# A change to a kernel

A Trainium2 kernel in raw Bass. Each change is traced through the code before it is run; then its result is given, and at the end why.

## The inputs

The reference program's inputs, by name, type and shape:

~~~text
x: float32 [16, 64, 128]
ctx_1024: float32 [16, 1601, 128]
mask_BxS2_bk0: bool [16, 1601]
L0_xattn_Wq: float32 [128, 1024]
L0_xattn_Wkv: float32 [128, 2048]
L0_xattn_Wo: float32 [1024, 128]
L0_xattn_ln1_w: float32 [128]
L0_xattn_ln1_b: float32 [128]
L0_xattn_ln2_w: float32 [128]
L0_xattn_ln2_b: float32 [128]
L0_attn_norm_w: float32 [128]
L0_attn_norm_b: float32 [128]
L0_attn_W_in: float32 [128, 256]
L0_attn_W_gate: float32 [128, 256]
L0_attn_W_dt: float32 [256, 256]
L0_attn_b_dt: float32 [256]
L0_attn_W_B: float32 [256, 16]
L0_attn_W_C: float32 [256, 16]
L0_attn_A_log: float32 [256, 16]
L0_attn_W_out: float32 [256, 128]
L0_ffn_g1: float32 [128]
L0_ffn_g2: float32 [128]
L0_ffn_Wq: float32 [128, 128]
L0_ffn_Wkc: float32 [32, 128]
L0_ffn_Wvc: float32 [32, 128]
L0_ffn_Wo: float32 [128, 128]
L0_ffn_Wr: float32 [8, 128]
L0_ffn_expert_bias: float32 [8]
L0_ffn_sW1: float32 [128, 128]
L0_ffn_sW2: float32 [128, 128]
L0_ffn_sW3: float32 [128, 128]
L0_ffn_eW1: float32 [8, 128, 128]
L0_ffn_eW2: float32 [8, 128, 128]
L0_ffn_eW3: float32 [8, 128, 128]
L1_xattn_g1: float32 [128]
L1_xattn_b1: float32 [128]
L1_xattn_g2: float32 [128]
L1_xattn_b2: float32 [128]
L1_xattn_Wq: float32 [128, 1024]
L1_xattn_Wkv: float32 [128, 2048]
L1_xattn_Wout: float32 [1024, 128]
L1_attn_in_proj_w: float32 [512, 128]
L1_attn_conv_w: float32 [256, 1, 4]
L1_attn_conv_b: float32 [256]
L1_attn_A_log: float32 [4]
L1_attn_dt_w: float32 [4, 256]
L1_attn_dt_b: float32 [4]
L1_attn_B_w: float32 [256, 256]
L1_attn_C_w: float32 [256, 256]
L1_attn_D: float32 [4]
L1_attn_ln_w: float32 [256]
L1_attn_ln_b: float32 [256]
L1_attn_out_proj_w: float32 [128, 256]
L1_ffn_w_gate: float32 [352, 128]
L1_ffn_w_up: float32 [352, 128]
L1_ffn_w_down: float32 [128, 352]
~~~

## The kernel

This version passes the check below. Parts that the changes do not touch are left out, as marked.

~~~python
from contextlib import ExitStack
import numpy as np
import concourse.bass as bass
from concourse import mybir
F32 = mybir.dt.float32
F16 = mybir.dt.float16
BF16 = mybir.dt.bfloat16
U8 = mybir.dt.uint8
U32 = mybir.dt.uint32
I32 = mybir.dt.int32
ALU = mybir.AluOpType
ACT = mybir.ActivationFunctionType
AX = mybir.AxisListType
P = 128
B, L, D = 16, 64, 128
TOK = B * L
NT = TOK // P
PAIRS = B // 2
S = 1601
# ... lines 20 to 32 left out
    def __init__(self, eng, sem, base=0):
        self.eng, self.sem, self.base, self.n = eng, sem, base, 0
    def mark(self, ins):
        self.n += 1
        return ins.then_inc(self.sem, 1)
    def wait(self):
        self.eng.wait_ge(self.sem, self.base + self.n)
    def link(self, ins):
        self.mark(ins)
        self.wait()
# ... lines 43 to 59 left out
    ident, fold = glob["ident"], glob["fold"]
    made = glob["sem"](f"{name}_made")
# ... lines 62 to 72 left out
def cross_attention(nc, glob, name, ctx_dram, mask_dram, w_dram):
    masked = mask_dram is not None
    ident, fold, xres = glob["ident"], glob["fold"], glob["xres"]
    with ExitStack() as st:
        def sb(n, shape, dt=F32):
            return st.enter_context(nc.sbuf_tensor(f"{name}_{n}", shape, dt))
        def sem(n):
            return glob["sem"](f"{name}_{n}")
        psum = st.enter_context(nc.psum_tensor(f"{name}_psum", [P, 8, 512], F32))
# ... lines 82 to 86 left out
        vec = sb("vec", [P, 4])
        w1, b1, w2, b2 = (vec[:, k:k + 1] for k in range(4))
# ... lines 89 to 137 left out
        with ExitStack() as pre:
            def tmp(n, shape, dt=F32):
                return pre.enter_context(nc.sbuf_tensor(f"{name}_{n}", shape, dt))
# ... lines 141 to 282 left out
def attention_loop(nc, glob, name, st, sb, sem, psum, held, mask_dram, load_raw, raw, context, context_stats, context_normal):
    ident, xres = glob["ident"], glob["xres"]
# ... lines 285 to 288 left out
    NC_ = HL // P
# ... lines 290 to 344 left out
    def items(par, first, last, pre=False):
# ... lines 346 to 384 left out
        def ready(self, item, bank=1):
            return 2 * (base_items(self.i, self.par, self.first, 0) + self.index[item]) + 1 + bank
        def free(self, item, bank=1):
# ... lines 388 to 393 left out
        def ready(self, item, bank=1):
# ... lines 395 to 417 left out
        at, w = a * 1024 + 512 * bank, min(4, KT - 8 * a - 4 * bank) * P
        return x[:, at:at + w], aux[:, 512 * bank:512 * bank + w]
    def queries_part(a, bank, aux, q, k):
        src = aux[:, 512 * bank:512 * bank + 512].rearrange("p (c h k l) -> p c h k l", h=2, k=2, l=L)[:, :, :, k, :]
# ... lines 422 to 476 left out
            def scores(u, par, half, b, i):
                j, chunks = u // 2, slice((u % 2) * NC_ // 2, (u % 2 + 1) * NC_ // 2)
                if u == 0:
                    pe.wait_ge(shift_in, (b + 1) * 16)
                if u == 2 * KT and par == 0:
                    pe.wait_ge(pair_ready, i + 1)
                s = 1 if j == KT else 0
                k_hi, k_lo = (latTp[0][:, :], latTp[1][:, :]) if s else (
                    xT_hi[par][:, j * P:(j + 1) * P], xT_lo[par][:, j * P:(j + 1) * P])
                if not (isinstance(half, int) and half + u < RING):
                    pe.wait_ge(p_lo_ready, half + u - RING + 1)
                out = score[u % RING].rearrange("p (c k) -> p c k", k=P)
                pe.matmul(out, k_hi, q_hi[s][par][:, chunks, :], start=True, stop=False)
                pe.matmul(out, k_hi, q_lo[s][par][:, chunks, :], start=False, stop=False)
                pe.matmul(out, k_lo, q_hi[s][par][:, chunks, :], start=False, stop=True).then_inc(s_ready, 1)
# ... lines 492 to 763 left out
            def project(a, at, ready, pair, used=None):
                steps = Steps(v, out_steps, pair * OUT_STEPS + 2 * a)
                v.wait_ge(aux_ready, ready)
                if a == 0 and used is not None:
                    v.wait_ge(later_q_used, used)
                if a == 0 and not (isinstance(pair, int) and pair == 0):
                    v.wait_ge(sum_steps, pair * SUM_STEPS)
                heads = out_heads(a)
                for g in range(0, len(heads), 3):
                    hs = heads[g:g + 3]
                    src = at[:, 512 * (g // 3):512 * (g // 3) + (D + 1) * len(hs)].rearrange("p (h d) -> p h d", d=D + 1)
                    steps.mark(v.reciprocal(rec[:, hs[0]:hs[0] + len(hs)], src[:, :, D]))
                steps.wait()
                for g in range(0, len(heads), 3):
                    hs = heads[g:g + 3]
                    src = at[:, 512 * (g // 3):512 * (g // 3) + (D + 1) * len(hs)].rearrange("p (h d) -> p h d", d=D + 1)
                    r = rec[:, hs[0]:hs[0] + len(hs)].unsqueeze(2).to_broadcast([P, len(hs), D])
                    ins = v.tensor_tensor(prod[:, hs[0]:hs[0] + len(hs), :], src[:, :, 0:D], r, ALU.mult)
                ins.then_inc(aux_free, 2)
# ... lines 783 to 820 left out
def selective_scan(nc, glob, w):
    name, ident, xres = "ssm", glob["ident"], glob["xres"]
    DI, N = 256, 16
    KH = DI // P
    with ExitStack() as st:
        def sb(n, shape, dt=F32):
            return st.enter_context(nc.sbuf_tensor(f"{name}_{n}", shape, dt))
        def sem(n):
            return glob["sem"](f"{name}_{n}")
        psum = st.enter_context(nc.psum_tensor(f"{name}_psum", [P, 8, 512], F32))
        slot = [psum[:, 2 * k:2 * k + 2, :].rearrange("p a b -> p (a b)") for k in range(4)]
        vec, b_dt = sb("vec", [P, 2]), sb("b_dt", [P, KH])
# ... lines 833 to 835 left out
        stats, mv = sb("stats", [P, NT, 6]), sb("mv", [P, NT, 2])
        r1, r2, rt, rv = (sb(n, [P, NT]) for n in ("r1", "r2", "rt", "rv"))
# ... lines 838 to 840 left out
        pick = sb("pick", [3 * 2 * N, 2 * N, P], BF16)
# ... lines 842 to 848 left out
        weights_in, steps_v, norm_ready, turned, xnT_ready = (sem(n) for n in ("weights_in", "steps_v", "norm_ready", "turned", "xnT_ready"))
        z_made, z_ready, gate_made, gate_ready = (sem(n) for n in ("z_made", "z_ready", "gate_made", "gate_ready"))
        dt_made, dt_in_ready, dt_ready, bc_made, bc_high, bc_ready = (sem(n) for n in ("dt_made", "dt_in_ready", "dt_ready", "bc_made", "bc_high", "bc_ready"))
        pick_ready, A_ready, soft_steps = sem("pick_ready"), sem("A_ready"), sem("soft_steps")
        b_ready, c_ready, c_copied, decay_ready, drive_ready, state_ready, read_ready, summed = (
            sem(n) for n in ("b_ready", "c_ready", "c_copied", "decay_ready", "drive_ready", "state_ready", "read_ready", "summed"))
        gated, out_made, res_ready = sem("gated"), sem("out_made"), sem("res_ready")
# ... lines 856 to 867 left out
        with nc.Block() as block:
# ... lines 869 to 881 left out
            def _(pool):
                pool.memset(pick[:, :, :], 0.0).then_inc(pick_ready, 1)
                for g in range(3):
                    pool.wait_ge(pick_ready, g + 1)
                    pool.affine_select(out=pick[:, :, :], in_=pick[:, :, :], compare_op=ALU.not_equal, fill=1.0, base=-2 * N * g,
                                       pattern=[[-1, 2 * N], [0, P]], channel_multiplier=1).then_inc(pick_ready, 1)
# ... lines 888 to 898 left out
            def _(pe):
# ... lines 900 to 905 left out
                def product(dst, parts, made):
                    for c in range(2):
                        cols = slice(c * 512, c * 512 + 512)
                        for n, (a, b) in enumerate(parts):
                            ins = pe.matmul(dst[:, cols], a, b[:, cols], start=n == 0, stop=n == len(parts) - 1)
                    ins.then_inc(made, 1)
# ... lines 912 to 925 left out
                def rows(o):
                    for dst, at, made in ((b_row, 0, b_ready), (c_psum, N, c_ready)):
# ... lines 928 to 931 left out
                        for c in range(2):
                            cols = slice(c * 512, c * 512 + 512)
# ... lines 934 to 936 left out
                def sums(s, q, start, stop):
                    for k in range(KH):
                        pe.wait_ge(read_ready, s * KH + k + 1)
                        for c in range(2):
                            cols = slice(c * 512, c * 512 + 512)
# ... lines 942 to 990 left out
            def _(v):
# ... lines 992 to 994 left out
                for x, r in ((xn, r2), (u, r1)):
                    for t in range(NT):
                        ins = v.tensor_scalar(x[:, t, :], xres[:, t, :], mv[:, t, 0:1], r[:, t:t + 1], ALU.subtract, ALU.mult)
                    ins.then_inc(norm_ready, 1)
# ... lines 999 to 1009 left out
                for k in range(KH):
# ... lines 1011 to 1015 left out
                    v.memset(dtx[k][:, :].rearrange("p (b l) -> p b l", l=L)[:, :, 0:1], 1e30).then_inc(dt_ready, 1)
                def body(o):
# ... lines 1018 to 1022 left out
                    for k in range(KH):
# ... lines 1024 to 1027 left out
                        v.tensor_tensor_scan(state[o.q][k][:, :], decay[o.q][k][:, :], drive[k][:, :], 0.0, ALU.mult, ALU.add).then_inc(state_ready, 1)
# ... lines 1029 to 1034 left out
                v.wait_ge(out_made, 1)
                v.wait_ge(res_ready, 1)
                res = xres[:, :, :].rearrange("p t d -> p (t d)")
                steps.link(v.tensor_tensor(res, res, slot[2], ALU.add))
def expert_block(nc, glob, w):
    name, ident, xres = "moe", glob["ident"], glob["xres"]
    NE, TOP, NH, DK = 8, 2, 4, 32
    Q, K4, VR, O, UP, GATED, DOWN = 0, 1, 2, 3, 4, 4 + 1 + NE, 4 + 2 * (1 + NE)
# ... lines 1043 to 1048 stand in the diff
        def sem(n):
            return glob["sem"](f"{name}_{n}")
        psum = st.enter_context(nc.psum_tensor(f"{name}_psum", [P, 8, 512], F32))
        slot = [psum[:, 2 * k:2 * k + 2, :].rearrange("p a b -> p (a b)") for k in range(4)]
        W, WT = sb("W", [P, NW, D]), sb("WT", [P, NW, D])
        vec, bias_r = sb("vec", [P, 2]), sb("bias_r", [P, NE])
        stats, mv = sb("stats", [P, NT, 6]), sb("mv", [P, NT, 2])
# ... lines 1056 to 1099 stand in the diff
                sp.dma_start(bias_r[:, :], w["expert_bias"].rearrange("(o e) -> o e", o=1).to_broadcast([P, NE])).then_inc(bias_in, 16)
# ... lines 1101 to 1298 stand in the diff
                steps.link(v.tensor_tensor(rv[:, :], mean, mean, ALU.mult))
                steps.link(v.scalar_tensor_tensor(rv[:, :], rv[:, :], RMS_EPS, var, ALU.add, ALU.add))
                rsqrt(v, steps, r1[:, :], rv[:, :], rt[:, :])
                for t in range(NT):
# ... lines 1303 to 1314 stand in the diff
                steps.link(v.tensor_reduce(col[2][:, :], rw[:, :, :], AX.X, ALU.add))
                steps.link(v.reciprocal(col[2][:, :], col[2][:, :]))
                steps.link(v.tensor_tensor(rw[:, :, :], rw[:, :, :], col[2][:, :].unsqueeze(2).to_broadcast(wide), ALU.mult))
                for t in range(NT):
                    steps.mark(v.max(best[:, t, :], rw[:, t, :]))
                steps.wait()
                for t in range(NT):
                    steps.mark(v.max_index(place[:, t, :], best[:, t, :], rw[:, t, :]))
                v.tensor_tensor(col[0][:, :], best[:, :, 1], best[:, :, 0], ALU.subtract).then_inc(top_less, 1)
                steps.wait()
                steps.link(v.tensor_copy(placef[:, :, :], place[:, :, 0:TOP]))
                for k in range(TOP):
                    steps.mark(v.tensor_tensor(eq[k][:, :, :], numberf[:, :].unsqueeze(1).to_broadcast(wide),
                                               placef[:, :, k:k + 1].to_broadcast(wide), ALU.is_equal))
                v.wait_ge(top_exp, 1)
                steps.link(v.tensor_scalar(col[2][:, :], col[1][:, :], 1.0, None, ALU.add))
                steps.link(v.reciprocal(col[2][:, :], col[2][:, :]))
                steps.link(v.tensor_tensor(col[3][:, :], col[1][:, :], col[2][:, :], ALU.mult))
# ... lines 1333 to 1357 stand in the diff
        r = slice(32 * g, 32 * g + 32)
        steps.mark(v.tensor_tensor(rest[r, :], src[r, :], parts[r, :], ALU.subtract))
    steps.wait()
    for g in (1, 2):
        r = slice(32 * g, 32 * g + 32)
        ins = steps.mark(v.tensor_copy(parts[r, :], rest[r, :]))
    steps.wait()
    r = slice(64, 96)
    steps.link(v.tensor_tensor(rest[r, :], rest[r, :], parts[r, :], ALU.subtract))
    v.tensor_copy(parts[r, :], rest[r, :]).then_inc(ready, 1)
def state_space_block(nc, glob, w):
    name, ident, xres = "ssd", glob["ident"], glob["xres"]
    DI, NH, DC = 256, 4, 4
    KH = DI // P
    IN, OUT, BW, CW = 0, 4, 6, 10
    NW = 14
    DW = NW * P
    PR = NT // 2
    with ExitStack() as st:
        def sb(n, shape, dt=F32):
            return st.enter_context(nc.sbuf_tensor(f"{name}_{n}", shape, dt))
        def sem(n):
            return glob["sem"](f"{name}_{n}")
        psum = st.enter_context(nc.psum_tensor(f"{name}_psum", [P, 8, 512], F32))
        slot = [psum[:, 2 * k:2 * k + 2, :].rearrange("p a b -> p (a b)") for k in range(4)]
        W, WT, dtw, dtwT = sb("W", [P, NW, P]), sb("WT", [P, NW, P]), sb("dtw", [NH, DI]), sb("dtwT", [P, KH, NH])
# ... lines 1384 to 1386 left out
        until, after, unseen = sb("until", [P, P]), sb("after", [P, P]), sb("unseen", [P, P])
        stats, mv = sb("stats", [P, NT, 6]), sb("mv", [P, NT, 2])
        r1, rt, rv = (sb(n, [P, NT]) for n in ("r1", "rt", "rv"))
# ... lines 1390 to 1399 left out
        (matrices_in, vectors_in, steps_v, steps_p, masks_ready, norm_ready, wt_made, wt_ready, turned, uT_ready, x_made, z_made, conv_steps,
         conv_ready, xs_ready, zs_ready, b_made, c_made, bc_ready_a, bc_ready_v, dt_made, dneg_ready, dt_exp, dt_ln, A_exp) = (
            sem(n) for n in ("matrices_in", "vectors_in", "steps_v", "steps_p", "masks_ready", "norm_ready", "wt_made", "wt_ready", "turned", "uT_ready", "x_made",
# ... lines 1403 to 1412 left out
        with nc.Block() as block:
# ... lines 1414 to 1443 left out
            def _(pe):
# ... lines 1445 to 1457 left out
                def product(dst, parts, made):
                    for c in range(2):
                        cols = slice(c * 512, c * 512 + 512)
                        for n, (a, b) in enumerate(parts):
                            ins = pe.matmul(dst[:, cols], a, b[:, cols], start=n == 0, stop=n == len(parts) - 1)
                    ins.then_inc(made, 1)
# ... lines 1464 to 1500 left out
                def pairs(n):
# ... lines 1502 to 1505 left out
                    for t in range(2):
                        cols = slice((2 * n + t) * P, (2 * n + t + 1) * P)
# ... lines 1508 to 1657 left out
    steps.link(v.tensor_reduce(scale, x, AX.X, ALU.max, apply_absolute_value=True))
# ... lines 1659 to 1667 left out
def fp4_block(nc, glob, w):
    name, ident, xres = "fp4", glob["ident"], glob["xres"]
    I, BLOCK = 352, 16
    IT = -(-I // P)
    REST = I - (IT - 1) * P
    width = [P] * (IT - 1) + [REST]
    GROUPS = 4
    GT = NT // GROUPS
    WB = (2 * IT * D + I) // BLOCK
    HB = GT * I // BLOCK
    DOWN = 2 * IT * D
    with ExitStack() as st:
        def sb(n, shape, dt=F32):
            return st.enter_context(nc.sbuf_tensor(f"{name}_{n}", shape, dt))
        def sem(n):
            return glob["sem"](f"{name}_{n}")
        psum = st.enter_context(nc.psum_tensor(f"{name}_psum", [P, 8, 512], F32))
        slot = [psum[:, 2 * k:2 * k + 2, :].rearrange("p a b -> p (a b)") for k in range(4)]
# ... lines 1686 to 1688 left out
        stats, mv = sb("stats", [P, NT, 6]), sb("mv", [P, NT, 2])
        r1, rt, rv = (sb(n, [P, NT]) for n in ("r1", "rt", "rv"))
        big, xn = sb("big", [P, max(WB, HB), BLOCK]), sb("xn", [P, max(WB, HB), BLOCK])
        scale, rinv = sb("scale", [P, max(WB, HB)]), sb("rinv", [P, max(WB, HB)])
# ... lines 1693 to 1699 left out
        with nc.Block() as block:
# ... lines 1701 to 1714 left out
            def _(pe):
# ... lines 1716 to 1744 left out
                def product(t):
                    pe.wait_ge(hT_ready, t + 1)
                    for k in range(IT):
                        ins = pe.matmul(slot[3][:, t * P:(t + 1) * P], hT[t % 2][0:width[k], k, :], downT[0:width[k], k, :],
                                        start=k == 0, stop=k == IT - 1)
                    ins.then_inc(out_made, 1)
# ... lines 1751 to 1780 left out
            def _(v):
                steps = Steps(v, steps_v)
                def fp4(x):
                    blocks = x.shape[1]
# ... lines 1785 to 1790 left out
                steps.wait()
# ... lines 1792 to 1794 left out
                v.wait_ge(zeroed, 1)
                fp4(Wall[:, :].rearrange("p (b k) -> p b k", k=BLOCK)).then_inc(wq_ready, 1)
                for t in range(NT):
                    v.wait_ge(gate_ready, t + 1)
                    v.wait_ge(up_made, t + 1)
                    v.tensor_tensor(h[:, t, :], act_gate[t % 2][:, :], psum[:, 2 * (t % 2) + 1, 0:I], ALU.mult).then_inc(h_ready, 1)
                    if t % GT == GT - 1:
                        v.wait_ge(h_ready, t + 1)
                        fp4(h[:, t - GT + 1:t + 1, :].rearrange("p t (b k) -> p (t b) k", k=BLOCK)).then_inc(hq_ready, 1)
                v.wait_ge(out_made, NT)
                res = xres[:, :, :].rearrange("p t d -> p (t d)")
                steps.link(v.tensor_tensor(res, res, slot[3], ALU.add))
def perceiver(nc, ins, out):
    with ExitStack() as ctx:
        taken = []
        glob = {"sem": lambda n: taken.append(nc.alloc_semaphore(n)) or taken[-1]}
        for n, shape in (("ident", [P, P]), ("fold", [P, P]), ("xres", [P, NT, D])):
            glob[n] = ctx.enter_context(nc.sbuf_tensor(n, shape, F32))
        xres = glob["xres"]
        x_in, x_out = glob["sem"]("x_in"), glob["sem"]("x_out")
        def weights(prefix):
            return {n[len(prefix):]: a for n, a in ins.items() if n.startswith(prefix)}
        def end_stage():
            nc.clear_and_free_semaphores(taken)
            nc.all_engine_barrier()
            taken.clear()
        with nc.Block() as block:
            @block.sync
            def _(sp):
                sp.dma_start(xres[:, :, :], ins["x"].rearrange("b l d -> (b l) d").rearrange("(t p) d -> p t d", p=P)).then_inc(x_in, 16)
                sp.wait_ge(x_in, 16)
        constants(nc, glob, "const")
        end_stage()
        w = weights("L0_xattn_")
        cross_attention(nc, glob, "x0", ins["ctx_1024"], None,
                        {"Wq": w["Wq"], "Wkv": w["Wkv"], "Wo": w["Wo"], "w1": w["ln1_w"], "b1": w["ln1_b"], "w2": w["ln2_w"], "b2": w["ln2_b"]})
        end_stage()
        selective_scan(nc, glob, weights("L0_attn_"))
        end_stage()
        expert_block(nc, glob, weights("L0_ffn_"))
        end_stage()
        w = weights("L1_xattn_")
        cross_attention(nc, glob, "x1", ins["ctx_1024"], ins["mask_BxS2_bk0"],
                        {"Wq": w["Wq"], "Wkv": w["Wkv"], "Wo": w["Wout"], "w1": w["g1"], "b1": w["b1"], "w2": w["g2"], "b2": w["b2"]})
        end_stage()
        state_space_block(nc, glob, weights("L1_attn_"))
        end_stage()
        fp4_block(nc, glob, weights("L1_ffn_"))
        end_stage()
        with nc.Block() as block:
            @block.sync
            def _(sp):
                sp.dma_start(out.rearrange("b l d -> (b l) d").rearrange("(t p) d -> p t d", p=P), xres[:, :, :]).then_inc(x_out, 16)
                sp.wait_ge(x_out, 16)
def kernel(**inputs):
    import concourse.bacc as bacc
    from concourse.bass_utils import run_bass_kernel_spmd
    nc = bacc.Bacc("TRN2", target_bir_lowering=False, num_devices=1)
    arrays, ins = {}, {}
    for name, a in inputs.items():
        a = np.ascontiguousarray(a)
        arrays[f"in_{name}"] = a
        ins[name] = nc.dram_tensor(f"in_{name}", a.shape, mybir.dt.from_np(a.dtype), kind="ExternalInput").ap()
# ... lines 1858 to 1861 left out
~~~

## The check

Each version is built for the chip and then run in the instruction-level simulator with its race detector on. The run must end, and the outputs must be finite and agree with the reference within bounds. A version can fail by a data race, a semaphore race, a deadlock, NaN or inf, wrong values, a read of memory that it has not written, or a refusal by the build. The simulator fills memory that was never written with NaN and refuses most reads of bytes that still belong to an earlier tile.

## Change 1, to the kernel above

~~~diff
--- before.py
+++ after.py
@@ -1043,6 +1043,8 @@
     NW = 4 + 3 * (1 + NE)
     GT = 4
     GROUPS = NT // GT
+    WR = DK + NE
+    WT_ITEMS = [range(0, UP)] + [range(k, min(k + 8, NW)) for k in range(UP, NW, 8)]
     with ExitStack() as st:
         def sb(n, shape, dt=F32):
             return st.enter_context(nc.sbuf_tensor(f"{name}_{n}", shape, dt))
@@ -1056,44 +1058,42 @@
         r1, r2, rt, rv = (sb(n, [P, NT]) for n in ("r1", "r2", "rt", "rv"))
         u, nx, xf = sb("u", [P, NT, D]), sb("nx", [P, NT, D]), sb("xf", [P, NT, D])
         nxT, qT, k4T, xfT = (sb(n, [P, TOK]) for n in ("nxT", "qT", "k4T", "xfT"))
-        vals = sb("vals", [P, NT, DK])
-        mxs, sums = ([sb(f"{n}{g}", [P, NH * GT]) for g in range(GROUPS)] for n in ("mxs", "sums"))
-        less = [sb(f"less{g}", [P, NH * GT, L]) for g in range(GROUPS)]
-        probs = [sb(f"probs{g}", [P, NH * GT, P]) for g in range(GROUPS)]
-        probsT = sb("probsT", [P, NH * GT, P])
-        heads_out, heads_outT = sb("heads_out", [P, GT * D]), sb("heads_outT", [P, GT * D])
+        vals = sb("vals", [P, NT, 2, DK])
+        mxs, sums = ([sb(f"{n}{g}", [P, GT, NH]) for g in range(GROUPS)] for n in ("mxs", "sums"))
+        less, probs = ([sb(f"{n}{g}", [P, GT, NH, L]) for g in range(GROUPS)] for n in ("less", "probs"))
+        probsT = [sb(f"probsT{g}", [P, GT, NH // 2, P]) for g in range(GROUPS)]
+        heads_outT = [sb(f"heads_outT{g}", [P, GT * P]) for g in range(GROUPS)]
         lg, rw = sb("lg", [P, NT, NE]), sb("rw", [P, NT, NE])
         col = [sb(f"col{k}", [P, NT]) for k in range(4)]
         best, place = sb("best", [P, NT, 8]), sb("place", [P, NT, 8], U32)
         placef, eq = sb("placef", [P, NT, TOP]), [sb(f"eq{k}", [P, NT, NE]) for k in range(TOP)]
         number, numberf = sb("number", [P, NE], I32), sb("numberf", [P, NE])
-        comb3 = sb("comb3", [P, NT, 96])
-        pick, comb, comb_rest = sb("pick", [96, NE, P], BF16), sb("comb", [96, TOK], BF16), sb("comb_rest", [96, TOK])
+        comb = sb("comb", [P, NT, NE])
         act_a = [sb(f"act_a{k}", [P, TOK]) for k in range(2)]
         hid = [sb(f"hid{k}", [P, TOK]) for k in range(2)]
-        outT = sb("outT", [P, TOK])
-        (zeroed, heads_in, up_in, gated_in, down_in, bias_in, steps_v, norm_ready, turned, wt_made, wt_act, wt_dve, nxT_ready, qkv_made, qkv_ready) = (
-            sem(n) for n in ("zeroed", "heads_in", "up_in", "gated_in", "down_in", "bias_in", "steps_v", "norm_ready", "turned", "wt_made", "wt_act", "wt_dve", "nxT_ready", "qkv_made", "qkv_ready"))
-        (s_made, less_ready, exp_ready, probs_ready, pT_made, pT_ready, ho_made, ho_ready, hoT_made, hoT_ready, o_made, x1_ready) = (
-            sem(n) for n in ("s_made", "less_ready", "exp_ready", "probs_ready", "pT_made", "pT_ready", "ho_made", "ho_ready", "hoT_made", "hoT_ready", "o_made", "x1_ready"))
-        (xf_ready, xf_turned, xfT_ready, lg_made, rw_less, rw_exp, top_less, top_exp, comb_ready, comb_made, comb_high, parts_ready) = (
-            sem(n) for n in ("xf_ready", "xf_turned", "xfT_ready", "lg_made", "rw_less", "rw_exp", "top_less", "top_exp", "comb_ready", "comb_made", "comb_high", "parts_ready"))
-        (up_made, gated_made, cb_made, silu_ready, mixed, hid_ready, out_made, outT_ready, out_turned, pick_ready, res_ready) = (
-            sem(n) for n in ("up_made", "gated_made", "cb_made", "silu_ready", "mixed", "hid_ready", "out_made", "outT_ready", "out_turned", "pick_ready", "res_ready"))
-        def wt_item(n):
-            return range(8 * n, min(8 * n + 8, NW))
+        (counted, heads_in, up_in, gated_in, down_in, bias_in, steps_v, norm_ready, turned, wt_made, wt_ready, nxT_ready) = (
+            sem(n) for n in ("counted", "heads_in", "up_in", "gated_in", "down_in", "bias_in", "steps_v", "norm_ready", "turned", "wt_made", "wt_ready", "nxT_ready"))
+        (q_made, k_made, v_made, q_ready, k_ready, v_ready, s_made, less_ready, exp_ready, probs_ready, pT_made, pT_ready, ho_made, ho_ready, o_made, x1_ready) = (
+            sem(n) for n in ("q_made", "k_made", "v_made", "q_ready", "k_ready", "v_ready", "s_made", "less_ready", "exp_ready", "probs_ready",
+                             "pT_made", "pT_ready", "ho_made", "ho_ready", "o_made", "x1_ready"))
+        pT_ready_v = sem("pT_ready_v")
+        (xf_ready, xf_turned, xfT_ready, lg_made, lg_read, rw_less, rw_exp, top_less, top_exp, comb_ready) = (
+            sem(n) for n in ("xf_ready", "xf_turned", "xfT_ready", "lg_made", "lg_read", "rw_less", "rw_exp", "top_less", "top_exp", "comb_ready"))
+        (up_made, gated_made, silu_ready, hid_ready, down_made, added, res_ready) = (
+            sem(n) for n in ("up_made", "gated_made", "silu_ready", "hid_ready", "down_made", "added", "res_ready"))
+        def scores(g):
+            return psum[:, 0:NH, g * GT * L:(g + 1) * GT * L].rearrange("p h (t c) -> p t h c", c=L)
         with nc.Block() as block:
             @block.sync
             def _(sp):
-                sp.wait_ge(zeroed, 1)
-                for k, n in enumerate(("g1", "g2")):
-                    sp.dma_start(vec[:, k:k + 1], w[n].rearrange("(d o) -> d o", o=1)).then_inc(heads_in, 16)
                 sp.dma_start(W[:, Q, :], w["Wq"]).then_inc(heads_in, 16)
                 for h in range(NH):
                     sp.dma_start(W[DK * h:DK * h + DK, K4, :], w["Wkc"]).then_inc(heads_in, 16)
                 sp.dma_start(W[0:DK, VR, :], w["Wvc"]).then_inc(heads_in, 16)
-                sp.dma_start(W[DK:DK + NE, VR, :], w["Wr"]).then_inc(heads_in, 16)
+                sp.dma_start(W[DK:WR, VR, :], w["Wr"]).then_inc(heads_in, 16)
                 sp.dma_start(W[:, O, :], w["Wo"]).then_inc(heads_in, 16)
+                for k, n in enumerate(("g1", "g2")):
+                    sp.dma_start(vec[:, k:k + 1], w[n].rearrange("(d o) -> d o", o=1)).then_inc(heads_in, 16)
                 for at, s, e, loaded in ((UP, "sW1", "eW1", up_in), (GATED, "sW3", "eW3", gated_in), (DOWN, "sW2", "eW2", down_in)):
                     sp.dma_start(W[:, at, :], w[s]).then_inc(loaded, 16)
                     sp.dma_start(W[:, at + 1:at + 1 + NE, :], w[e].rearrange("e f d -> f e d")).then_inc(loaded, 16)
@@ -1101,198 +1101,180 @@
             HEADS_IN = 16 * (2 + 1 + NH + 3)
             @block.gpsimd
             def _(pool):
-                pool.memset(W[:, VR, :], 0.0).then_inc(zeroed, 1)
-                pool.memset(comb3[:, :, :], 0.0)
-                for g in range(GROUPS):
-                    ins = pool.memset(probs[g][:, :, :], 0.0)
-                ins.then_inc(zeroed, 1)
-                pool.iota(number[:, :], pattern=[[1, NE]], base=0, channel_multiplier=0).then_inc(zeroed, 1)
-                pool.memset(pick[:, :, :], 0.0).then_inc(pick_ready, 1)
-                for g in range(3):
-                    pool.wait_ge(pick_ready, g + 1)
-                    pool.affine_select(out=pick[:, :, :], in_=pick[:, :, :], compare_op=ALU.not_equal, fill=1.0, base=-32 * g,
-                                       pattern=[[-1, NE], [0, P]], channel_multiplier=1).then_inc(pick_ready, 1)
+                pool.iota(number[:, :], pattern=[[1, NE]], base=0, channel_multiplier=0).then_inc(counted, 1)
                 pool.wait_ge(x1_ready, GROUPS)
                 pool.tensor_tensor(xres[:, :, :], xres[:, :, :], u[:, :, :], ALU.add).then_inc(res_ready, 1)
             @block.tensor
             def _(pe):
-                pe.wait_ge(heads_in, HEADS_IN)
-                for n, loaded in enumerate((up_in, gated_in, down_in, down_in)):
-                    pe.wait_ge(loaded, 32)
-                    for k, j in enumerate(wt_item(n)):
-                        ins = pe.transpose(slot[n][:, k * P:(k + 1) * P], W[:, j, :], ident[:, :])
-                    ins.then_inc(wt_made, 1)
-                pe.wait_ge(norm_ready, 1)
-                pe.wait_ge(wt_act, 1)
-                for t in range(NT):
-                    ins = pe.transpose(slot[0][:, t * P:(t + 1) * P], nx[:, t, :], ident[:, :])
-                ins.then_inc(turned, 1)
-                pe.wait_ge(wt_act, 2)
-                pe.wait_ge(wt_dve, 2)
-                pe.wait_ge(nxT_ready, 1)
                 def product(dst, lhs, rhs, made):
                     for c in range(2):
                         cols = slice(c * 512, c * 512 + 512)
                         ins = pe.matmul(dst[:, cols], lhs, rhs[:, cols], start=True, stop=True)
                     ins.then_inc(made, 1)
-                product(slot[1], WT[:, Q, :], nxT, qkv_made)
-                product(slot[2], WT[:, K4, :], nxT, qkv_made)
-                for t in range(NT):
-                    ins = pe.matmul(slot[3][:, t * DK:(t + 1) * DK], nxT[:, t * P:(t + 1) * P], WT[:, VR, 0:DK], start=True, stop=True)
-                ins.then_inc(qkv_made, 1)
-                pe.wait_ge(qkv_ready, 3)
-                for g in range(GROUPS):
-                    for t in range(GT):
-                        cols = slice((g * GT + t) * P, (g * GT + t + 1) * P)
+                def weights(n, dst):
+                    for k, j in enumerate(WT_ITEMS[n]):
+                        rows = WR if j == VR else P
+                        ins = pe.transpose(dst[:, k * P:k * P + rows], W[0:rows, j, :], ident[0:rows, 0:rows])
+                    ins.then_inc(wt_made, 1)
+                pe.wait_ge(heads_in, HEADS_IN)
+                weights(0, slot[0])
+                pe.wait_ge(norm_ready, 1)
+                for t in range(NT):
+                    ins = pe.transpose(slot[1][:, t * P:(t + 1) * P], nx[:, t, :], ident[:, :])
+                ins.then_inc(turned, 1)
+                pe.wait_ge(wt_ready, 1)
+                pe.wait_ge(nxT_ready, 1)
+                product(slot[2], WT[:, Q, :], nxT, q_made)
+                product(slot[3], WT[:, K4, :], nxT, k_made)
+                pe.wait_ge(q_ready, 1)
+                pe.wait_ge(k_ready, 1)
+                for t in range(NT):
+                    for b in range(2):
+                        own = slice(t * P + L * b, t * P + L * b + L)
                         for h in range(NH):
                             r = slice(DK * h, DK * h + DK)
-                            ins = pe.matmul(psum[:, NH * g + h, t * P:(t + 1) * P], qT[r, cols], k4T[r, cols], start=True, stop=True)
-                    ins.then_inc(s_made, 1)
-                for g in range(GROUPS):
-                    bank = NH * g
+                            ins = pe.matmul(psum[L * b:L * b + L, h, t * L:(t + 1) * L], qT[r, own], k4T[r, own], start=True, stop=True)
+                ins.then_inc(s_made, 1)
+                for t in range(NT):
+                    for b in range(2):
+                        for r in (slice(0, L), slice(L, P)):
+                            ins = pe.matmul(slot[2][r, (2 * t + b) * DK:(2 * t + b + 1) * DK], nxT[:, t * P + L * b:t * P + L * b + L], WT[:, VR, 0:DK],
+                                            start=True, stop=True)
+                ins.then_inc(v_made, 1)
+                for n in range(1, len(WT_ITEMS)):
+                    pe.wait_ge((up_in, gated_in, down_in, down_in)[n - 1], 32)
+                    if n == 2:
+                        pe.wait_ge(v_ready, 1)
+                    if n > 2:
+                        pe.wait_ge(wt_ready, n - 1)
+                    weights(n, slot[2 + n % 2])
+                def turn(g):
                     pe.wait_ge(probs_ready, g + 1)
-                    for k in range(NH * GT):
-                        ins = pe.transpose(psum[:, bank + k // 4, (k % 4) * P:(k % 4 + 1) * P], probs[g][:, k, :], ident[:, :])
+                    for t in range(GT):
+                        for k in range(NH // 2):
+                            at = (2 * t + k) * P
+                            ins = pe.transpose(slot[g][:, at:at + P], probs[g][:, t, 2 * k:2 * k + 2, :].rearrange("p h c -> p (h c)"), ident[:, :])
                     ins.then_inc(pT_made, 1)
-                    pe.wait_ge(pT_ready, 2 * g + 2)
-                    for h in range(NH):
-                        for t in range(GT):
-                            ins = pe.matmul(psum[:, bank, t * D + h * DK:t * D + h * DK + DK], probsT[:, h * GT + t, :],
-                                            vals[:, g * GT + t, :], start=True, stop=True)
+                def values(g):
+                    pe.wait_ge(wt_ready, len(WT_ITEMS))
+                    pe.wait_ge((pT_ready, pT_ready_v)[g], 1)
+                    for t in range(GT):
+                        for b in range(2):
+                            for h in range(NH):
+                                r = slice(L * (h % 2), L * (h % 2) + L)
+                                ins = pe.matmul(psum[DK * h:DK * h + DK, 4 + g, t * P + L * b:t * P + L * b + L], vals[r, g * GT + t, b, :],
+                                                probsT[g][r, t, h // 2, L * b:L * b + L], start=True, stop=True)
                     ins.then_inc(ho_made, 1)
+                def project(g):
                     pe.wait_ge(ho_ready, g + 1)
                     for t in range(GT):
-                        ins = pe.transpose(psum[:, bank + 1, t * P:(t + 1) * P], heads_out[:, t * D:(t + 1) * D], ident[:, :])
-                    ins.then_inc(hoT_made, 1)
-                    pe.wait_ge(hoT_ready, g + 1)
-                    for t in range(GT):
-                        ins = pe.matmul(psum[:, bank + 2, t * P:(t + 1) * P], heads_outT[:, t * P:(t + 1) * P], WT[:, O, :], start=True, stop=True)
+                        ins = pe.matmul(psum[:, 6 + g, t * P:(t + 1) * P], heads_outT[g][:, t * P:(t + 1) * P], WT[:, O, :], start=True, stop=True)
                     ins.then_inc(o_made, 1)
+                turn(0)
+                values(0)
+                turn(1)
+                project(0)
+                values(1)
+                project(1)
                 pe.wait_ge(xf_ready, 1)
                 for t in range(NT):
-                    ins = pe.transpose(slot[2][:, t * P:(t + 1) * P], xf[:, t, :], ident[:, :])
+                    ins = pe.transpose(slot[0][:, t * P:(t + 1) * P], xf[:, t, :], ident[:, :])
                 ins.then_inc(xf_turned, 1)
                 pe.wait_ge(xfT_ready, 1)
-                for t in range(NT):
-                    ins = pe.matmul(slot[3][:, t * NE:(t + 1) * NE], xfT[:, t * P:(t + 1) * P], WT[:, VR, DK:DK + NE], start=True, stop=True)
-                ins.then_inc(lg_made, 1)
                 def down(e):
                     pe.wait_ge(hid_ready, e + 1)
-                    for c in range(2):
-                        cols = slice(c * 512, c * 512 + 512)
-                        ins = pe.matmul(slot[3][:, cols], WT[:, DOWN + e, :], hid[e % 2][:, cols], start=e == 0, stop=e == NE)
-                    if e == NE:
-                        ins.then_inc(out_made, 1)
+                    if e == 1:
+                        pe.wait_ge(lg_read, 1)
+                    if e > 1:
+                        pe.wait_ge(added, e - 1)
+                    for t in range(NT):
+                        ins = pe.matmul(slot[2 + e % 2][:, t * P:(t + 1) * P], hid[e % 2][:, t * P:(t + 1) * P], WT[:, DOWN + e, :], start=True, stop=True)
+                    ins.then_inc(down_made, 1)
                 for e in range(NE + 1):
                     if e:
                         pe.wait_ge(silu_ready, e)
                     product(slot[0], WT[:, UP + e, :], xfT, up_made)
-                    if e == 1:
-                        pe.wait_ge(hid_ready, 1)
-                    elif e:
-                        pe.wait_ge(mixed, e - 1)
+                    if e:
+                        pe.wait_ge(hid_ready, e)
                     product(slot[1], WT[:, GATED + e, :], xfT, gated_made)
-                    if e == 1:
-                        pe.wait_ge(comb_ready, 1)
-                        pe.wait_ge(rw_less, 1)
+                    if e == 0:
                         for t in range(NT):
-                            ins = pe.transpose(slot[2][0:96, t * P:(t + 1) * P], comb3[:, t, :], ident[:, :])
-                        ins.then_inc(comb_made, 1)
-                        pe.wait_ge(parts_ready, 1)
-                        pe.wait_ge(pick_ready, 4)
-                    if e:
-                        if e > 1:
-                            pe.wait_ge(hid_ready, e)
-                        product(slot[2], pick[:, e - 1, :], comb, cb_made)
+                            ins = pe.matmul(slot[3][:, t * NE:(t + 1) * NE], xfT[:, t * P:(t + 1) * P], WT[:, VR, DK:WR], start=True, stop=True)
+                        ins.then_inc(lg_made, 1)
+                    else:
                         down(e - 1)
                 down(NE)
-                pe.wait_ge(outT_ready, 1)
-                for t in range(NT):
-                    ins = pe.transpose(slot[0][:, t * P:(t + 1) * P], outT[:, t * P:(t + 1) * P], ident[:, :])
-                ins.then_inc(out_turned, 1)
             @block.scalar
             def _(act):
-                for n in (0, 2):
+                def weights(n, src):
+                    items = WT_ITEMS[n]
                     act.wait_ge(wt_made, n + 1)
-                    act.activation(WT[:, wt_item(n)[0]:wt_item(n)[-1] + 1, :].rearrange("p j d -> p (j d)"),
-                                   slot[n][:, 0:len(wt_item(n)) * P], ACT.Copy).then_inc(wt_act, 1)
+                    if n == 0:
+                        act.activation(WT[:, 0:VR, :].rearrange("p j d -> p (j d)"), src[:, 0:VR * P], ACT.Copy)
+                        act.activation(WT[:, VR, 0:WR], src[:, VR * P:VR * P + WR], ACT.Copy)
+                        act.activation(WT[:, O, :], src[:, O * P:(O + 1) * P], ACT.Copy).then_inc(wt_ready, 1)
+                    else:
+                        act.activation(WT[:, items[0]:items[-1] + 1, :].rearrange("p j d -> p (j d)"), src[:, 0:len(items) * P], ACT.Copy).then_inc(wt_ready, 1)
+                def exps(g):
+                    act.wait_ge(less_ready, g + 1)
+                    act.activation(less[g][:, :, :, :], less[g][:, :, :, :], ACT.Exp, scale=float(1.0 / np.sqrt(np.float32(DK)))).then_inc(exp_ready, 1)
+                weights(0, slot[0])
                 act.wait_ge(turned, 1)
-                act.activation(nxT[:, :], slot[0], ACT.Copy, scale=vec[:, 0:1]).then_inc(nxT_ready, 1)
-                act.wait_ge(qkv_made, 1)
-                act.activation(qT[:, :], slot[1], ACT.Copy).then_inc(qkv_ready, 1)
-                act.wait_ge(qkv_made, 3)
-                act.activation(vals[:, :, :].rearrange("p t d -> p (t d)"), slot[3][:, 0:NT * DK], ACT.Copy).then_inc(qkv_ready, 1)
+                act.activation(nxT[:, :], slot[1], ACT.Copy, scale=vec[:, 0:1]).then_inc(nxT_ready, 1)
+                act.wait_ge(q_made, 1)
+                act.activation(qT[:, :], slot[2], ACT.Copy).then_inc(q_ready, 1)
+                act.wait_ge(v_made, 1)
+                act.activation(vals[:, :, :, :].rearrange("p t b d -> p (t b d)"), slot[2][:, 0:2 * NT * DK], ACT.Copy).then_inc(v_ready, 1)
+                exps(0)
+                weights(1, slot[3])
+                exps(1)
+                for n in range(2, len(WT_ITEMS)):
+                    weights(n, slot[2 + n % 2])
+                act.wait_ge(pT_made, 1)
+                act.activation(probsT[0][:, :, :, :].rearrange("p t k c -> p (t k c)"), slot[0], ACT.Copy).then_inc(pT_ready, 1)
                 for g in range(GROUPS):
-                    act.wait_ge(less_ready, 2 * g + 2)
-                    act.activation(less[g][:, :, :], less[g][:, :, :], ACT.Exp, scale=float(1.0 / np.sqrt(np.float32(DK)))).then_inc(exp_ready, 1)
-                for g in range(GROUPS):
-                    act.wait_ge(pT_made, g + 1)
-                    act.activation(probsT[:, 0:8, :].rearrange("p k t -> p (k t)"), slot[2 * g], ACT.Copy).then_inc(pT_ready, 1)
                     act.wait_ge(ho_made, g + 1)
-                    act.activation(heads_out[:, :], psum[:, NH * g, :], ACT.Copy).then_inc(ho_ready, 1)
-                    act.wait_ge(hoT_made, g + 1)
-                    act.activation(heads_outT[:, :], psum[:, NH * g + 1, :], ACT.Copy).then_inc(hoT_ready, 1)
+                    act.activation(heads_outT[g][:, :], psum[:, 4 + g, :], ACT.Copy).then_inc(ho_ready, 1)
                 act.wait_ge(xf_turned, 1)
-                act.activation(xfT[:, :], slot[2], ACT.Copy, scale=vec[:, 1:2]).then_inc(xfT_ready, 1)
-                act.wait_ge(rw_less, 1)
-                act.activation(rw[:, :, :], lg[:, :, :], ACT.Exp).then_inc(rw_exp, 1)
-                act.wait_ge(top_less, 1)
-                act.activation(col[1][:, :], col[0][:, :], ACT.Exp).then_inc(top_exp, 1)
+                act.activation(xfT[:, :], slot[0], ACT.Copy, scale=vec[:, 1:2]).then_inc(xfT_ready, 1)
                 for e in range(NE + 1):
                     if e == 1:
-                        act.wait_ge(comb_made, 1)
-                        act.activation(comb[:, :], slot[2][0:96, :], ACT.Copy).then_inc(comb_high, 1)
+                        act.wait_ge(rw_less, 1)
+                        act.activation(rw[:, :, :], lg[:, :, :], ACT.Exp).then_inc(rw_exp, 1)
+                        act.wait_ge(top_less, 1)
+                        act.activation(col[1][:, :], col[0][:, :], ACT.Exp).then_inc(top_exp, 1)
                     act.wait_ge(up_made, e + 1)
-                    if e == 2:
-                        act.wait_ge(hid_ready, 1)
-                    elif e > 2:
-                        act.wait_ge(mixed, e - 2)
+                    if e > 1:
+                        act.wait_ge(hid_ready, e - 1)
                     act.activation(act_a[e % 2][:, :], slot[0], ACT.Silu).then_inc(silu_ready, 1)
-                act.wait_ge(out_made, 1)
-                act.activation(outT[:, :], slot[3], ACT.Copy).then_inc(outT_ready, 1)
             @block.vector
             def _(v):
                 steps = Steps(v, steps_v)
                 normal_stats(v, steps, xres, stats, mv)
                 twice_normal(v, steps, mv, r1, r2, rt, rv, RMS_EPS)
                 for t in range(NT):
-                    steps.mark(v.tensor_scalar(u[:, t, :], xres[:, t, :], mv[:, t, 0:1], r1[:, t:t + 1], ALU.subtract, ALU.mult))
-                for t in range(NT):
                     ins = v.tensor_scalar(nx[:, t, :], xres[:, t, :], mv[:, t, 0:1], r2[:, t:t + 1], ALU.subtract, ALU.mult)
                 ins.then_inc(norm_ready, 1)
-                for n in (1, 3):
-                    v.wait_ge(wt_made, n + 1)
-                    v.tensor_copy(WT[:, wt_item(n)[0]:wt_item(n)[-1] + 1, :].rearrange("p j d -> p (j d)"),
-                                  slot[n][:, 0:len(wt_item(n)) * P]).then_inc(wt_dve, 1)
-                v.wait_ge(qkv_made, 2)
-                v.tensor_copy(k4T[:, :], slot[2]).then_inc(qkv_ready, 1)
+                for t in range(NT):
+                    steps.mark(v.tensor_scalar(u[:, t, :], xres[:, t, :], mv[:, t, 0:1], r1[:, t:t + 1], ALU.subtract, ALU.mult))
+                v.wait_ge(k_made, 1)
+                v.tensor_copy(k4T[:, :], slot[3]).then_inc(k_ready, 1)
+                blocks = [P, GT, NH, L]
+                v.wait_ge(s_made, 1)
                 for g in range(GROUPS):
-                    v.wait_ge(s_made, g + 1)
-                    own = []
-                    for b in range(2):
-                        r = slice(L * b, L * b + L)
-                        own.append((r, psum[r, NH * g:NH * g + NH, :].rearrange("p h (t c) -> p (h t) c", c=P)[:, :, L * b:L * b + L]))
-                    for r, s in own:
-                        steps.mark(v.tensor_reduce(mxs[g][r, :], s, AX.X, ALU.max))
-                    steps.wait()
-                    for r, s in own:
-                        v.tensor_tensor(less[g][r, :, :], s, mxs[g][r, :].unsqueeze(2).to_broadcast([L, NH * GT, L]), ALU.subtract).then_inc(less_ready, 1)
-                v.wait_ge(zeroed, 2)
+                    steps.link(v.tensor_reduce(mxs[g][:, :, :], scores(g), AX.X, ALU.max))
+                    v.tensor_tensor(less[g][:, :, :, :], scores(g), mxs[g][:, :, :].unsqueeze(3).to_broadcast(blocks), ALU.subtract).then_inc(less_ready, 1)
                 for g in range(GROUPS):
                     v.wait_ge(exp_ready, g + 1)
-                    steps.link(v.tensor_reduce(sums[g][:, :], less[g][:, :, :], AX.X, ALU.add))
-                    steps.link(v.reciprocal(sums[g][:, :], sums[g][:, :]))
-                    for b in range(2):
-                        r = slice(L * b, L * b + L)
-                        ins = v.tensor_tensor(probs[g][r, :, L * b:L * b + L], less[g][r, :, :],
-                                              sums[g][r, :].unsqueeze(2).to_broadcast([L, NH * GT, L]), ALU.mult)
-                    ins.then_inc(probs_ready, 1)
+                    steps.link(v.tensor_reduce(sums[g][:, :, :], less[g][:, :, :, :], AX.X, ALU.add))
+                    steps.link(v.reciprocal(sums[g][:, :, :], sums[g][:, :, :]))
+                    v.tensor_tensor(probs[g][:, :, :, :], less[g][:, :, :, :], sums[g][:, :, :].unsqueeze(3).to_broadcast(blocks), ALU.mult).then_inc(probs_ready, 1)
+                v.wait_ge(pT_made, 2)
+                v.tensor_copy(probsT[1][:, :, :, :].rearrange("p t k c -> p (t k c)"), slot[1]).then_inc(pT_ready_v, 1)
                 for g in range(GROUPS):
-                    v.wait_ge(pT_made, g + 1)
-                    v.tensor_copy(probsT[:, 8:16, :].rearrange("p k t -> p (k t)"), slot[2 * g + 1]).then_inc(pT_ready, 1)
                     v.wait_ge(o_made, g + 1)
                     part = u[:, g * GT:(g + 1) * GT, :].rearrange("p t d -> p (t d)")
-                    v.tensor_tensor(part, part, psum[:, NH * g + 2, :], ALU.add).then_inc(x1_ready, 1)
+                    v.tensor_tensor(part, part, psum[:, 6 + g, :], ALU.add).then_inc(x1_ready, 1)
                 v.wait_ge(x1_ready, GROUPS)
                 normal_stats(v, steps, u, stats, mv)
                 mean, var = (mv[:, :, k:k + 1].rearrange("p t o -> p (t o)") for k in range(2))
@@ -1303,12 +1285,32 @@
                     ins = v.tensor_scalar(xf[:, t, :], u[:, t, :], r1[:, t:t + 1], None, ALU.mult)
                 ins.then_inc(xf_ready, 1)
                 wide = [P, NT, NE]
-                v.wait_ge(zeroed, 3)
+                def hidden(e):
+                    v.wait_ge(silu_ready, e + 1)
+                    v.wait_ge(gated_made, e + 1)
+                    if e > 1:
+                        v.wait_ge(down_made, e - 1)
+                    v.tensor_tensor(hid[e % 2][:, :], act_a[e % 2][:, :], slot[1], ALU.mult).then_inc(hid_ready, 1)
+                def add(e):
+                    v.wait_ge(down_made, e + 1)
+                    if e == 0:
+                        v.wait_ge(res_ready, 1)
+                        res = xres[:, :, :].rearrange("p t d -> p (t d)")
+                        v.tensor_tensor(res, res, slot[2], ALU.add).then_inc(added, 1)
+                        return
+                    v.wait_ge(added, e)
+                    for t in range(NT):
+                        ins = v.scalar_tensor_tensor(xres[:, t, :], slot[2 + e % 2][:, t * P:(t + 1) * P], comb[:, t, e - 1:e], xres[:, t, :],
+                                                     ALU.mult, ALU.add)
+                    ins.then_inc(added, 1)
+                hidden(0)
+                v.wait_ge(counted, 1)
                 steps.mark(v.tensor_copy(numberf[:, :], number[:, :]))
                 v.wait_ge(lg_made, 1)
                 v.wait_ge(bias_in, 16)
                 logits = slot[3][:, 0:NT * NE].rearrange("p (t e) -> p t e", e=NE)
-                steps.link(v.tensor_tensor(lg[:, :, :], logits, bias_r[:, :].unsqueeze(1).to_broadcast(wide), ALU.add))
+                v.tensor_tensor(lg[:, :, :], logits, bias_r[:, :].unsqueeze(1).to_broadcast(wide), ALU.add).then_inc(lg_read, 1)
+                v.wait_ge(lg_read, 1)
                 steps.link(v.tensor_reduce(col[0][:, :], lg[:, :, :], AX.X, ALU.max))
                 v.tensor_tensor(lg[:, :, :], lg[:, :, :], col[0][:, :].unsqueeze(2).to_broadcast(wide), ALU.subtract).then_inc(rw_less, 1)
                 v.wait_ge(rw_exp, 1)
@@ -1333,25 +1335,14 @@
                 for k in range(TOP):
                     steps.mark(v.tensor_tensor(eq[k][:, :, :], eq[k][:, :, :], col[2 + k][:, :].unsqueeze(2).to_broadcast(wide), ALU.mult))
                 steps.wait()
-                for g in range(3):
-                    ins = v.tensor_tensor(comb3[:, :, 32 * g:32 * g + NE], eq[0][:, :, :], eq[1][:, :, :], ALU.add)
-                ins.then_inc(comb_ready, 1)
-                for e in range(NE + 1):
-                    if e == 1:
-                        three_parts(v, steps, slot[2], comb, comb_rest, comb_high, parts_ready)
-                    v.wait_ge(silu_ready, e + 1)
-                    v.wait_ge(gated_made, e + 1)
-                    if e == 0:
-                        v.tensor_tensor(hid[0][:, :], act_a[0][:, :], slot[1], ALU.mult).then_inc(hid_ready, 1)
-                    else:
-                        v.tensor_tensor(act_a[e % 2][:, :], act_a[e % 2][:, :], slot[1], ALU.mult).then_inc(mixed, 1)
-                        v.wait_ge(cb_made, e)
-                        v.wait_ge(mixed, e)
-                        v.tensor_tensor(hid[e % 2][:, :], act_a[e % 2][:, :], slot[2], ALU.mult).then_inc(hid_ready, 1)
-                v.wait_ge(out_turned, 1)
-                v.wait_ge(res_ready, 1)
-                res = xres[:, :, :].rearrange("p t d -> p (t d)")
-                steps.link(v.tensor_tensor(res, res, slot[0], ALU.add))
+                v.tensor_tensor(comb[:, :, :], eq[0][:, :, :], eq[1][:, :, :], ALU.add).then_inc(comb_ready, 1)
+                for e in range(1, NE + 1):
+                    hidden(e)
+                    if e == 2:
+                        v.wait_ge(comb_ready, 1)
+                    add(e - 1)
+                add(NE)
+                v.wait_ge(added, NE + 1)
 def three_parts(v, steps, src, parts, rest, high, ready):
     v.wait_ge(high, 1)
     for g in (1, 2):
~~~

### Trace

1. The diff, hunk by hunk.
 - Constants: WR = 32+8 = 40. WT_ITEMS = items 0–3, 4–11, 12–19, 20–27, 28–30 (NW = 31).
 - SBUF: `vals` doubled to [P,8,2,32]. `less` and `probs` are [P,4,4,64] per group, with `probsT` and `heads_outT` per group. `comb` is [P,8,8]. The `pick`/`comb3`/`outT` buffers are gone.
 - Semaphores: 46 names replace 50. `scores(g)` views banks 0–3, columns 256g onward.
 - SP: no `zeroed` wait, and vec is loaded later. Pool: only iota and the residual add.
 - PE: weights, 64-wide block scores, doubled values, per-group turn/values/project, and `down` per expert into slot 2 or 3.
 - ACT: new order of copies and exps. DVE: block softmax, then `hidden`/`add` with `scalar_tensor_tensor` into xres.

2. Loads. Is HEADS_IN still right? Q 1, K4 4, VR 2, O 1, vec 2 make 10 DMAs, and 16*(2+1+4+3) = 160. The memset of `W[:, VR, :]` is gone. Are unwritten rows read? `W[0:rows, j, :]` with rows = 40 takes rows 0–31 (Wvc) and 32–39 (Wr). The output has 40 columns, ACT copies exactly `src[:, VR*P:VR*P+WR]`, and later reads use columns 0:32 and 32:40. Nothing unwritten is read. ACT reads vec only after `turned`, which PE posts after HEADS_IN.

3. Weight items. Item 1 is W 4–11 (up is 4–12). Item 2 is 12–19, needing up and gated. Item 3 is 20–27, gated and down. Item 4 is 28–30. The waits up, gated, down, down are cumulative on PE, so each is covered.
 Slots: n=1 in slot 3 (k copied, `k_ready`); n=2 in slot 2 (`v_ready`); n=3 in slot 3 waits `wt_ready` 2, which is item 1 copied; n=4 in slot 2 waits 3. Each reuse follows its evacuation.

4. Scores. Banks 0–3 held the item 0 transposes and the nx transposes; `wt_ready` 1 and `nxT_ready` 1 precede. For t=0, b=1, h=3: `psum[64:128, 3, 0:64]` from rows 96–127 of qT and k4T. Row tile h always writes bank h, so no two row tiles share a bank. The last trip, t=7, ends at column 512. All 128 partitions and 512 columns of four banks are written, so DVE meets no NaN there. Every matmul is start and stop, so the clearing of bits by later ones loses no data: by the Trainium skill's PSUM page, `first_mm` clears bits, not data.

5. Values projection. Slot 2 is rewritten after `q_ready`. Columns reach (15+1)*32 = 512, within bank 4. Both 64-partition halves get a copy per (t, b), and the copy of 512 columns fills `vals` exactly. PE writes bank 4 while DVE reads banks 0–3.

6. Softmax on DVE. `scores(g)` has free dims t, h, c with steps 64, 512, 1: three free dims. `mxs` broadcast over c matches [P,4,4,64]. Only one tensor input is in PSUM. `steps.link` separates max from subtract. ACT exponentiates after `less_ready`, and DVE sums after `exp_ready`.
 Can `turn(0)` overwrite bank 0 or 1 while scores(1) is still being read? `probs_ready` 1 is posted by a DVE instruction later than the subtract of g=1. Between them, `steps.link` waits for marked steps; the write of `less[1]` is not marked, but the marked sum and reciprocal of g=0 come after it on the same engine. The Trainium skill's VectorE page says a held instruction starts when earlier ones are finished, and that the pipeline drains between operations but gives no data visibility for read-after-write. Here the earlier operation is a PSUM reader. Two semaphore round trips (sum, reciprocal) and a third instruction in the same FIFO stand between its reads and the increment. The reader cannot still be consuming input when that later instruction completes, so the overwrite is ordered.

7. Deadlock check in this phase. ACT: qT, vals, exps(0), weights(1), exps(1), weights 2–4. PE needs `wt_ready` 2 for n=3. ACT gives it after exps(0), which needs only `less_ready` 1. DVE issues both subtracts after `s_made`, already posted. Both chains advance.

8. Turn, values, project. `probs[g][:, t, 2k:2k+2, :]` is [128,128]; transposed, partition 64*(h%2)+c holds key c of head h. `vals[r, g*GT+t, b, :]` with the same r gives K=64, M=32, output at quadrant h. This is correct for heads 0–3.
 `values(0)` writes bank 4 after `wt_ready` 5, so weights are out of banks 4–7.
 Are two row tiles writing one bank? h=0 uses rows 0–63 and h=1 rows 64–127, both in bank 4+g, in quadrants 0 and 1. The vendor line quoted on the PSUM page forbids different row tiles in one bank at once. The same page's measured collision between row tiles is for one bank × quadrant, and its rule guards by bank × quadrant. Each quadrant here is fed by one row tile only, since r depends on h alone. By that rule it is clean; some risk remains from a stricter reading.
 `project(g)` goes to bank 6+g after `ho_ready`. ACT reads bank 4 while PE turns into slot 1 (banks 2, 3). DVE copies slot 1 after `pT_made` 2, then reads bank 6 after `o_made` 1 while PE may write bank 5 or 7. These are disjoint banks.

9. u and x1. u is now written after nx with `steps.mark`; the next `steps.link` (max of g=0) waits for those marks before `part` is updated. Pool reads u after `x1_ready` 2, while later DVE lines only read u. Pool writes xres after every early DVE read of it, and `add(0)` waits `res_ready`.

10. Expert loop.
 - e=0: up in slot 0 after `xfT_ready`; gated in slot 1, whose last reader was the probsT[1] copy, waited through `pT_ready_v`; logits in bank 6, last read for x1.
 - e=1: silu 1, `hid_ready` 1, `down(0)` in slot 2, posting `down_made` 1. DVE does hidden(0), routing, hidden(1), add(0).
 - e=2: gated waits `hid_ready` 2; `down(1)` in slot 3 waits `lg_read`. hidden(2) needs `gated_made` 3 and `down_made` 1; add(1) then needs `down_made` 2 and `comb_ready`.
 - e=5: `down(4)` in slot 2 waits `added` 3, so add(2) has read slot 2. hidden(5) writes hid[1] after `down_made` 4, so down(3) has read it.
 - End: `down(8)` waits `hid_ready` 9 and `added` 7; add(6) ran before hidden(8). add(8) then closes `added` 9.
 - ACT writes act_a[e%2] after `hid_ready` e-1. Its routing exps at e=1 need DVE only after `lg_made`, which PE posts at e=0. No cycle.

11. Values of `down` and `add`. hid columns as lhsT and `WT[:, DOWN+e, :]` as rhs give [tokens, D], which is xres layout, so no final transpose is needed. Index e-1 of `comb` is expert e-1, with the shared expert unscaled at e=0. `scalar_tensor_tensor` has one PSUM tensor input, a [P,1] SBUF scalar and an SBUF tensor. `added` orders each xres read after the previous write. `numberf` is marked before later `steps` waits and follows `counted`. `lg` is waited through `lg_read`.

12. Weighing. Every new wait has one incrementing engine, and removed semaphores took both sides with them. The riskiest new access is `psum[DK*h:DK*h+DK, 4+g, ...]`, two row tiles in one bank. It is closed by the distinct quadrant per h. A bank-granular conflict check would be the first failure, if any. The forecast is that the version passes.

Verdict before the run: it passes the check (chance of passing: 84 in 100).

### Result

The version passed the check. It also gave the right result on a Trainium2 chip.

## Why change 1 passed

A near version failed with a data race:

~~~text
PsumBankConflict: PSUM bank conflict (core 0): DVE READ(moe_psum) and the earlier PE WRITE(moe_psum) both use PSUM bank 0, partitions 0-31, and nothing orders them: the earlier instruction is PE instruction #4437 and engine DVE is only synchronized with PE instructions through #4412.
Prior Instruction I-7048 :  PE Matmult out=[dt.float32@moe_psum_set+448:[[4096, 64], [1, 64]]] in=[dt.float32@moe_k4T_set+896:[[1024, 32], [1, 64]], dt.float32@moe_qT_set+896:[[1024, 32], [1, 64]]] start_tensor_calc=True stop_tensor_calc=True tile_size=(32, 64) tile_position=(0, 0) 
[cut]
~~~

From that version to this one:

~~~diff
--- before.py
+++ after.py
@@ -1129,12 +1129,11 @@
                 pe.wait_ge(q_ready, 1)
                 pe.wait_ge(k_ready, 1)
-                for g in range(GROUPS):
-                    for t in range(g * GT, (g + 1) * GT):
-                        for b in range(2):
-                            own = slice(t * P + L * b, t * P + L * b + L)
-                            for h in range(NH):
-                                r = slice(DK * h, DK * h + DK)
-                                ins = pe.matmul(psum[L * b:L * b + L, h, t * L:(t + 1) * L], qT[r, own], k4T[r, own], start=True, stop=True)
-                    ins.then_inc(s_made, 1)
+                for t in range(NT):
+                    for b in range(2):
+                        own = slice(t * P + L * b, t * P + L * b + L)
+                        for h in range(NH):
+                            r = slice(DK * h, DK * h + DK)
+                            ins = pe.matmul(psum[L * b:L * b + L, h, t * L:(t + 1) * L], qT[r, own], k4T[r, own], start=True, stop=True)
+                ins.then_inc(s_made, 1)
                 for t in range(NT):
                     for b in range(2):
@@ -1262,6 +1261,6 @@
                 v.tensor_copy(k4T[:, :], slot[3]).then_inc(k_ready, 1)
                 blocks = [P, GT, NH, L]
+                v.wait_ge(s_made, 1)
                 for g in range(GROUPS):
-                    v.wait_ge(s_made, g + 1)
                     steps.link(v.tensor_reduce(mxs[g][:, :, :], scores(g), AX.X, ALU.max))
                     v.tensor_tensor(less[g][:, :, :, :], scores(g), mxs[g][:, :, :].unsqueeze(3).to_broadcast(blocks), ALU.subtract).then_inc(less_ready, 1)
@@ -1827,4 +1826,11 @@
         end_stage()
         w = weights("L1_xattn_")
+        cross_attention(nc, glob, "x1", ins["ctx_1024"], ins["mask_BxS2_bk0"],
+                        {"Wq": w["Wq"], "Wkv": w["Wkv"], "Wo": w["Wout"], "w1": w["g1"], "b1": w["b1"], "w2": w["g2"], "b2": w["b2"]})
+        end_stage()
+        state_space_block(nc, glob, weights("L1_attn_"))
+        end_stage()
+        fp4_block(nc, glob, weights("L1_ffn_"))
+        end_stage()
         with nc.Block() as block:
             @block.sync
~~~

The tightest place is the score phase. `scores(g)` gives both groups the same banks 0 to 3: group 0 in columns 0 to 255, group 1 in columns 256 to 511. Columns do not separate accesses. The PSUM page and the message both treat an unordered pair as a conflict when it shares a bank and quadrant.

The passing code posts `ins.then_inc(s_made, 1)` once, after all eight `t`, and DVE does `v.wait_ge(s_made, 1)` before either group's max. No score matmul is then in flight during a DVE read.

The near version posted after each group and waited `g + 1`, so DVE could read group 0 while PE wrote group 1. The message fits exactly. Output offset 448 is `t` = 7, and tile position (0, 0) with 64 rows at partition 0 is `b` = 0, `h` = 0. That matmul is the 25th of group 1's 32. PE instruction #4437 minus 25 is #4412, the last of group 0, which is all that DVE had waited for. The printed part of the message does not name the DVE instruction; likely it is a group 0 read through `scores(0)`, the `tensor_reduce` or the subtract.

The change writes all these lines.

The trace in hindsight. The forecast was right. Step 5 comes nearest to the deciding point ("PE writes bank 4 while DVE reads banks 0–3"), with step 7's "after `s_made`, already posted". Neither says that the two groups share banks, nor that the single increment after the whole loop is what protects the first read. Step 12 ranked the `values` writes first, but the near version broke at the scores.

The result settles the doubt in step 8 for this kernel: two row tiles in one bank but different quadrants passed the check, and the chip's output was right. The ordering of `turn(0)` does not need the inference in step 6: before the last weights item PE waits for `wt_ready` 3, which ACT posts after `exps(1)`, and `exps(1)` waits for `less_ready` 2, reached only when both subtracts have completed.

To carry over. When a change packs two groups' matmul outputs into different columns of the same PSUM banks, check that the reader's wait covers the last matmul of both groups in that bank and quadrant, not only its own group's, or that PE waits for the read before it writes the second group there.
